# A change to a kernel

A Trainium2 kernel in Tile for eight cores. Each change is traced through the code before it is run; then its result is given, and at the end why.

## The inputs

From the reference program:

~~~python
kernel_name = 'mk_flamingo_gated_d2_seqx_r8_1dc51c'
~~~

The reference program's inputs, by name, type and shape, before any split over the cores:

~~~text
x: bfloat16 [4, 256, 128]
ctx_1024: bfloat16 [4, 256, 128]
g_xattn: bfloat16 [2]
g_ffn: bfloat16 [2]
L0_xattn_Wq: bfloat16 [128, 128]
L0_xattn_Wk: bfloat16 [128, 128]
L0_xattn_Wv: bfloat16 [128, 128]
L0_xattn_gru_wih: bfloat16 [384, 128]
L0_xattn_gru_whh: bfloat16 [384, 128]
L0_xattn_gru_bih: bfloat16 [384]
L0_xattn_gru_bhh: bfloat16 [384]
L0_xattn_slot_norm_w: bfloat16 [128]
L0_xattn_input_norm_w: bfloat16 [128]
L0_ffn_gate_w: bfloat16 [8, 128]
L0_ffn_We: bfloat16 [8, 128, 128]
L1_xattn_Wq: bfloat16 [128, 64]
L1_xattn_bq: bfloat16 [64]
L1_xattn_Wk: bfloat16 [128, 64]
L1_xattn_bk: bfloat16 [64]
L1_xattn_Wv: bfloat16 [128, 64]
L1_xattn_bv: bfloat16 [64]
L1_xattn_Wo: bfloat16 [1024, 128]
L1_xattn_bo: bfloat16 [128]
L1_ffn_W1: bfloat16 [8, 128, 512]
L1_ffn_b1: bfloat16 [8, 512]
L1_ffn_W2: bfloat16 [8, 512, 128]
L1_ffn_b2: bfloat16 [8, 128]
L1_ffn_Wr: bfloat16 [128, 8]
L1_ffn_br: bfloat16 [8]
~~~

## The kernel

This version passes the check below.

~~~python
import concourse.bass as bass
from concourse import mybir
from concourse.masks import make_identity
F32 = mybir.dt.float32
BF = mybir.dt.bfloat16
ALU = mybir.AluOpType
AF = mybir.ActivationFunctionType
AX = mybir.AxisListType
def input_shard_spec():
    return {
        "x": (("core_a", "core_b"), None, None),
        "ctx_1024": (("core_a", "core_b"), None, None),
    }
def bf16_of(v):
    import ml_dtypes
    return float(ml_dtypes.bfloat16(v))
def kernel(tc, ins, outs):
    nc = tc.nc
    V, S, G, PE, SY = nc.vector, nc.scalar, nc.gpsimd, nc.tensor, nc.sync
    out = outs[0]
    with tc.sbuf_pool(name="sb", bufs=1) as sb, tc.psum_pool(name="ps", bufs=1) as ps:
        cnt = [0]
        def T(shape, dt=F32, name=None):
            cnt[0] += 1
            return sb.tile(shape, dt, name=name or f"t{cnt[0]}")
        def P(tag, shape=(128, 512), dt=F32):
            cnt[0] += 1
            return ps.tile(list(shape), dt, tag=tag, name=f"p{cnt[0]}")
        def row(name):
            return ins[name].rearrange("(o d) -> o d", o=1)
        def col(name):
            return ins[name].rearrange("(d o) -> d o", o=1)
        with tc.manual_schedule():
            xs = T([128, 2, 128], BF, "xs")
            cs = T([128, 2, 128], BF, "cs")
            wk = T([128, 128], BF, "wk")
            wq = T([128, 128], BF, "wq")
            wv = T([128, 128], BF, "wv")
            wih = T([128, 3, 128], BF, "wih")
            whh = T([128, 3, 128], BF, "whh")
            swb = T([128, 2], BF, "swb")
            bn = T([128, 128], BF, "bn")
            gt = T([128, 4], BF, "gt")
            gw = T([8, 128], BF, "gw")
            we = T([128, 8, 128], BF, "we")
            wq1 = T([128, 64], BF, "wq1")
            wk1 = T([128, 64], BF, "wk1")
            wv1 = T([128, 64], BF, "wv1")
            bqkv = T([64, 3], BF, "bqkv")
            wo = T([128, 8, 128], BF, "wo")
            bo0 = T([128, 128], BF, "bo0")
            wr = T([128, 8], BF, "wr")
            br0 = T([128, 8], BF, "br0")
            b14 = T([128, 8, 128], BF, "b14")
            b2 = T([128, 128], BF, "b2")
            w3b = T([128, 128], BF, "w3b")
            w1 = T([128, 8, 512], BF, "w1")
            w2 = T([128, 8, 4, 128], BF, "w2")
            zt = T([128, 256], BF, "zt")
            def warm(n, bank):
                p = P(bank, (128, 256))
                for _ in range(n):
                    PE.matmul(p[:], lhsT=zt[:, 0:128], rhs=zt[:], start=True, stop=True)
            stx = T([128, 9], F32, "stx")
            dum = T([128, 1], F32, "dum")
            dum2 = T([128, 1], F32, "dum2")
            ident = T([128, 128], BF, "ident")
            identf = T([128, 128], F32, "identf")
            mh = T([128, 4], F32, "mh")
            eps2 = T([128, 128], BF, "eps2")
            half0 = T([128, 128], BF, "half0")
            one0 = T([128, 128], BF, "one0")
            ones2 = T([128, 2], BF, "ones2")
            ghb = T([128, 384], BF, "ghb")
            blk = T([128, 4, 128], BF, "blk")
            ehi = bf16_of(1e-6)
            SY.dma_start(out=xs[:], in_=ins["x"][0].rearrange("(p t) d -> p t d", t=2))
            S.dma_start(out=cs[:], in_=ins["ctx_1024"][0].rearrange("(p t) d -> p t d", t=2))
            V.memset(zt[:], 0.0)
            V.memset(ident[:], 1.0)
            warm(1, "s0")
            halft = PE.snap((PE.partition_id() % 2) * 128)
            warm(6, "s0")
            halfv = V.snap(V.partition_id() % 2)
            G.affine_select(out=ident[:], in_=ident[:], compare_op=ALU.is_equal, fill=0.0, base=0, pattern=[[-1, 128]], channel_multiplier=1)
            G.memset(dum[:], 0.0)
            G.memset(mh[:], -0.5)
            G.dma_start(out=swb[:, 0:1], in_=col("L0_xattn_slot_norm_w"))
            SY.dma_start(out=wk[:], in_=ins["L0_xattn_Wk"][:, :])
            S.dma_start(out=wq[:], in_=ins["L0_xattn_Wq"][:, :])
            SY.dma_start(out=swb[:, 1:2], in_=col("L0_xattn_input_norm_w"))
            S.dma_start(out=wv[:], in_=ins["L0_xattn_Wv"][:, :])
            SY.dma_start(out=wih[:], in_=ins["L0_xattn_gru_wih"].rearrange("(t p) d -> p t d", p=128))
            G.dma_start(out=whh[:], in_=ins["L0_xattn_gru_whh"].rearrange("(t p) d -> p t d", p=128))
            S.activation(dum2[:], dum[:], AF.Exp)
            V.memset(ghb[:], 0.0)
            V.memset(stx[:, 6:8], 0.0)
            V.memset(stx[:, 8:9], 128e-5)
            SY.dma_start(out=ghb[0:1, 0:256], in_=row("L0_xattn_gru_bih")[:, 0:256])
            SY.dma_start(out=ghb[32:33, :], in_=row("L0_xattn_gru_bhh"))
            SY.dma_start(out=bn[:], in_=row("L0_xattn_gru_bih")[:, 256:384].broadcast_to([128, 128]))
            SY.dma_start(out=gt[:, 0:2], in_=row("g_xattn").broadcast_to([128, 2]))
            SY.dma_start(out=gt[:, 2:4], in_=row("g_ffn").broadcast_to([128, 2]))
            SY.dma_start(out=we[:], in_=ins["L0_ffn_We"].rearrange("e d m -> d e m"))
            SY.dma_start(out=gw[:], in_=ins["L0_ffn_gate_w"][:, :])
            for i, (w, b) in enumerate((("q", wq1), ("k", wk1), ("v", wv1))):
                SY.dma_start(out=b[:], in_=ins["L1_xattn_W" + w][:, :])
                SY.dma_start(out=bqkv[:, i : i + 1], in_=col("L1_xattn_b" + w))
            SY.dma_start(out=wo[:], in_=ins["L1_xattn_Wo"].rearrange("(j p) d -> p j d", p=128))
            SY.dma_start(out=wr[:], in_=ins["L1_ffn_Wr"][:, :])
            def rpow(o, i):
                n = i.shape[1]
                G.tensor_tensor(o, i, mh[:, 0:n], op=ALU.pow)
            st = T([128, 2, 6], F32, "st")
            mv = T([128, 2, 2], F32, "mv")
            junk = T([128, 256], F32, "junk")
            pv = T([128, 6], F32, "pv")
            pr = T([128, 6], F32, "pr")
            xc = T([128, 2, 128], BF, "xc")
            xcT = T([128, 256], BF, "xcT")
            ctxT = T([128, 256], BF, "ctxT")
            swf = T([128, 2], F32, "swf")
            cen = T([128, 128], BF, "cen")
            m1 = T([128, 128], BF, "m1")
            g = T([128, 256], BF, "g")
            ctxw = T([128, 256], BF, "ctxw")
            wvT = T([128, 128], BF, "wvT")
            vcT = T([128, 256], BF, "vcT")
            wihT = T([128, 384], BF, "wihT")
            vp = T([128, 2, 384], BF, "vp")
            whhT = T([128, 384], BF, "whhT")
            dr = T([128, 2, 128], BF, "dr")
            th = T([128, 4], F32, "th")
            thh = T([128, 2], F32, "thh")
            thd = T([128, 128], F32, "thd")
            H = T([128, 2, 128], F32, "H0")
            HT = T([128, 256], BF, "HT0")
            hh = T([128, 128], F32, "hh")
            for t in range(2):
                V.bn_stats(st[:, t, :], xs[:, t, :])
            pc = P("t0", (128, 2, 128), BF)
            for t in range(2):
                PE.transpose(pc[:, t, :], cs[:, t, :], ident[:])
            for t in range(2):
                V.bn_aggr(mv[:, t, :], st[:, t, :])
            def ttr_c(t):
                V.tensor_tensor_reduce(out=junk[:, t * 128 : t * 128 + 128], in0=cs[:, t, :], in1=cs[:, t, :], scale=1 / 128, scalar=1e-6, op0=ALU.mult, op1=ALU.add, accum_out=pv[:, 4 + t : 5 + t])
            V.tensor_scalar(xc[:, 0, :], xs[:, 0, :], mv[:, 0, 0:1], None, op0=ALU.subtract)
            V.tensor_scalar(pv[:, 0:2], mv[:, :, 1], 1.0 + 1e-6, 1e-11, op0=ALU.mult, op1=ALU.add)
            V.tensor_scalar(pv[:, 2:4], mv[:, :, 1], 0.25, 0.25e-5, op0=ALU.mult, op1=ALU.add)
            G.memset(ones2[:], 1.0)
            rpow(pr[:, 0:4], pv[:, 0:4])
            V.tensor_scalar(xc[:, 1, :], xs[:, 1, :], mv[:, 1, 0:1], None, op0=ALU.subtract)
            ttr_c(0)
            V.tensor_copy(swf[:, 1:2], swb[:, 1:2])
            V.tensor_scalar(ctxw[:], pc[:].rearrange("p a b -> p (a b)"), swf[:, 1:2], None, op0=ALU.mult)
            ttr_c(1)
            V.tensor_scalar(swf[:, 0:1], swb[:, 0:1], 128.0 ** -0.5, None, op0=ALU.mult)
            rpow(pr[:, 4:6], pv[:, 4:6])
            warm(2, "s0")
            pm = P("a0", (128, 128))
            PE.matmul(pm[:], lhsT=wk[:], rhs=wq[:], start=True, stop=True)
            S.copy(m1[:], pm[:])
            S.copy(identf[:], ident[:])
            px = P("t1", (128, 2, 128), BF)
            for t in range(2):
                PE.transpose(px[:, t, :], xc[:, t, :], ident[:])
            S.copy(ctxT[:], pc[:].rearrange("p a b -> p (a b)"))
            V.tensor_copy(xcT[:], px[:].rearrange("p a b -> p (a b)"))
            warm(2, "s0")
            pg = []
            for mt in range(2):
                p = P(("a1", "s1")[mt], (128, 128))
                PE.matmul(p[:], lhsT=m1[:], rhs=ctxw[:, mt * 128 : mt * 128 + 128], start=True, stop=True)
                pg.append(p)
            pwv = P("g0", (128, 128), BF)
            PE.transpose(pwv[:], wv[:], ident[:])
            def row_bcast(rs, tag):
                rp = P(tag, (128, 256))
                for t in range(2):
                    PE.transpose(rp[:, t * 128 : t * 128 + 128], rs[:, t : t + 1].to_broadcast([128, 128]), identf[:])
                return rp
            rp = row_bcast(pr, "g1")
            S.activation(g[:, 0:128], pg[0][:], AF.Copy, scale=swf[:, 0:1])
            S.copy(wvT[:], pwv[:])
            rbc = T([128, 256], F32, "rbc0")
            S.copy(rbc[:], rp[:])
            V.tensor_scalar(g[:, 128:256], pg[1][:], swf[:, 0:1], None, op0=ALU.mult)
            def scores(HT, halves):
                sp = [P(("g" if halves else "s") + str(i), (128, 256)) for i in range(2)]
                if halves:
                    for k in range(2):
                        for mt in range(2):
                            PE.matmul(sp[mt][:, k * 128 : k * 128 + 128], lhsT=g[:, mt * 128 : mt * 128 + 128], rhs=HT[:, k * 128 : k * 128 + 128], start=True, stop=True)
                else:
                    for mt in range(2):
                        PE.matmul(sp[mt][:], lhsT=g[:, mt * 128 : mt * 128 + 128], rhs=HT[:], start=True, stop=True)
                return sp
            for t in range(2):
                V.tensor_scalar(dr[:, t, :], ident[:], pr[:, 2 + t : 3 + t], None, op0=ALU.mult)
            sp = scores(xcT, False)
            pvc = P("a1", (128, 256))
            PE.matmul(pvc[:], lhsT=wvT[:], rhs=ctxw[:], start=True, stop=True)
            ph = P("t1", (128, 2, 128))
            for t in range(2):
                PE.matmul(ph[:, t, :], lhsT=xc[:, t, :], rhs=dr[:, t, :], start=True, stop=True)
            pw = P("a0", (128, 2, 128), BF)
            for t in range(2):
                PE.transpose(pw[:, t, :], wih[:, t, :], ident[:])
            pwn = P("g1", (128, 128), BF)
            PE.transpose(pwn[:], wih[:, 2, :], ident[:])
            S.copy(vcT[:], pvc[:])
            S.copy(HT[:], ph[:].rearrange("p a b -> p (a b)"))
            S.copy(wihT[:, 256:384], pwn[:])
            S.activation(wihT[:, 0:256], pw[:].rearrange("p a b -> p (a b)"), AF.Copy, scale=0.5)
            pwh = P("g0", (128, 3, 128), BF)
            for t in range(3):
                PE.transpose(pwh[:, t, :], whh[:, t, :], ident[:])
            for t in range(2):
                G.tensor_scalar(H[:, t, :], xc[:, t, :], pr[:, 2 + t : 3 + t], 0.0, op0=ALU.mult, op1=ALU.add)
            G.tensor_scalar(hh[:], H[:, 0, :], 0.5, 0.0, op0=ALU.mult, op1=ALU.add)
            G.tensor_scalar(cen[:], ident[:], 1.0, -1.0 / 128, op0=ALU.mult, op1=ALU.add)
            G.memset(half0[:], 0.0)
            G.memset(eps2[:], 0.0)
            G.memset(half0[0:1, :], 0.5)
            G.memset(half0[32:33, :], 0.5)
            G.memset(eps2[0:1, :], ehi)
            G.memset(eps2[32:33, :], 1e-6 - ehi)
            G.memset(one0[:], 0.0)
            G.memset(one0[0:1, :], 1.0)
            G.memset(bo0[:], 0.0)
            G.memset(br0[:], 0.0)
            G.memset(b14[:], 0.0)
            G.memset(b2[:], 0.0)
            G.memset(w3b[:], 0.0)
            SY.dma_start(out=bo0[0:1, :], in_=row("L1_xattn_bo"))
            SY.dma_start(out=br0[0:1, :], in_=row("L1_ffn_br"))
            SY.dma_start(out=b14[0:4, :, :], in_=ins["L1_ffn_b1"].rearrange("e (c h) -> c e h", c=4))
            SY.dma_start(out=b2[0:8, :], in_=ins["L1_ffn_b2"][:, :])
            SY.dma_start(out=w1[:], in_=ins["L1_ffn_W1"].rearrange("e d h -> d e h"))
            SY.dma_start(out=w2[:], in_=ins["L1_ffn_W2"].rearrange("e (c p) d -> p e c d", p=128))
            W = {}
            def late_small():
                gs = T([8, 1])
                V.tensor_reduce(gs[:], gw[:], axis=AX.X, op=ALU.add)
                ident2 = T([128, 64], BF, "ident2")
                V.tensor_tensor(ident2[:], ident[:, 0:64], ident[:, 64:128], op=ALU.add)
                V.tensor_scalar(gs[:], gs[:], 1.0 / 128, None, op0=ALU.mult)
                W["ident2"], W["gs"] = ident2, gs
            def late_pool():
                bf32 = T([64, 3])
                G.tensor_copy(bf32[:], bqkv[:])
                G.tensor_scalar(thh[:, 0:1], th[:, 0:1], 0.25, 0.0, op0=ALU.mult, op1=ALU.add)
                G.tensor_scalar(thh[:, 1:2], th[:, 0:1], -0.5, 0.0, op0=ALU.mult, op1=ALU.add)
                bqb = T([64, 128], BF, "bqb")
                G.tensor_scalar(bqb[:], bqkv[:, 0:1].to_broadcast([64, 128]), 0.125, 0.0, op0=ALU.mult, op1=ALU.add)
                W["bf32"], W["bqb"] = bf32, bqb
                G.tensor_scalar(thd[:], identf[:], thh[:, 1:2], 0.0, op0=ALU.mult, op1=ALU.add)
            def late_small2():
                gwc = T([8, 128])
                V.tensor_scalar(gwc[:], gw[:], W["gs"][:, 0:1], None, op0=ALU.subtract)
                W["gwc"] = gwc
            wec = T([128, 8, 128], BF, "wec")
            wecf = wec[:].rearrange("p e m -> p (e m)")
            W["wecf"] = wecf
            def late_g0():
                wef = we[:].rearrange("p e m -> p (e m)")
                W["pe"] = [P(f"a{i}") for i in range(2)]
                for i in range(2):
                    if i == 1:
                        yield
                    PE.matmul(W["pe"][i][:], lhsT=cen[:], rhs=wef[:, i * 512 : i * 512 + 512], start=True, stop=True)
            def late_e0(pvp):
                V.tensor_copy(wecf[:, 0:512], W["pe"][0][:])
                for t in range(2):
                    S.activation(vp[:, t, :], pvp[t][:], AF.Copy, scale=pr[:, 4 + t : 5 + t])
            def late_g1():
                pk = P("a0")
                for i, w in enumerate((wk1, wv1)):
                    PE.matmul(pk[0:64, i * 256 : i * 256 + 256], lhsT=w[:], rhs=ctxT[:], start=True, stop=True)
                yield
                po = P("a1")
                PE.matmul(po[:, 0:8], lhsT=W["gwc"][:], rhs=identf[0:8, 0:8], start=True, stop=True)
                PE.matmul(po[0:64, 256:384], lhsT=wq1[:], rhs=ident[:], start=True, stop=True)
                for j in range(8):
                    PE.matmul(po[0:64, 128:256], lhsT=W["ident2"][:], rhs=wo[:, j, :], start=j == 0, stop=j == 7)
                W["pk"], W["po"] = pk, po
            kT = T([64, 256], BF, "kT")
            vT = T([64, 256], BF, "vT")
            gwT = T([128, 8], F32, "gwT")
            wos = T([64, 128], BF, "wos")
            wqT = T([64, 128], BF, "wqT")
            ak = T([128, 256], BF, "ak")
            bqk = T([128, 256], F32, "bqk")
            v1 = T([128, 2, 128], BF, "v1")
            def late_e1():
                pk, po = W["pk"], W["po"]
                for i, dst in ((0, kT), (1, vT)):
                    S.activation(dst[:], pk[0:64, i * 256 : i * 256 + 256], AF.Identity, bias=W["bf32"][:, i + 1 : i + 2])
                qs = T([64, 1])
                V.tensor_reduce(qs[:], po[0:64, 256:384], axis=AX.X, op=ALU.add)
                V.tensor_copy(gwT[:], po[:, 0:8])
                V.tensor_scalar(qs[:], qs[:], 1.0 / 128, None, op0=ALU.mult)
                V.tensor_copy(wos[:], po[0:64, 128:256])
                V.tensor_scalar(wqT[:], po[0:64, 256:384], qs[:, 0:1], 0.125, op0=ALU.subtract, op1=ALU.mult)
            def late_g2():
                pa = P("a0", (128, 2, 256))
                PE.matmul(pa[:, 0, :], lhsT=wqT[:], rhs=kT[:], start=True, stop=True)
                PE.matmul(pa[:, 1, :], lhsT=W["bqb"][:], rhs=kT[:], start=True, stop=True)
                yield
                pb = P("a1", (128, 2, 128))
                for t in range(2):
                    PE.matmul(pb[:, t, :], lhsT=one0[:], rhs=bo0[:], start=True, stop=False)
                    PE.matmul(pb[:, t, :], lhsT=vT[:, t * 128 : t * 128 + 128], rhs=wos[:], start=False, stop=True)
                W["pa"], W["pb"] = pa, pb
            def late_e2():
                S.copy(ak[:], W["pa"][:, 0, :])
                S.copy(bqk[:], W["pa"][:, 1, :])
                S.copy(v1[:], W["pb"][:])
            x1 = T([128, 128], F32, "x1")
            xown = T([128, 128], F32, "xown")
            hx = T([128, 128], F32, "hx")
            rs = None
            for it in range(3):
                last = it == 2
                tiles = [0] if last else [0, 1]
                nt = len(tiles)
                if it > 0:
                    ss = T([128, 2], F32, f"ss{it}")
                    rs = T([128, 2], F32, f"rs{it}")
                    for t in range(2):
                        V.tensor_tensor_reduce(out=junk[:, t * 128 : t * 128 + 128], in0=H[:, t, :], in1=H[:, t, :], scale=1 / 128, scalar=4e-6, op0=ALU.mult, op1=ALU.add, accum_out=ss[:, t : t + 1])
                    rpow(rs[:], ss[:])
                    if not last:
                        G.tensor_scalar(hh[:], H[:, 0, :], 0.5, 0.0, op0=ALU.mult, op1=ALU.add)
                        late_pool()
                    HT = T([128, 256], BF, f"HT{it}")
                    for t in range(2):
                        p = P(f"t{t}", (128, 128))
                        PE.transpose(p[:], H[:, t, :], identf[:])
                        S.copy(HT[:, t * 128 : t * 128 + 128], p[:])
                    scp = scores(HT, True)
                    sp = [T([128, 256], F32, f"sp{it}{i}") for i in range(2)]
                    for i in range(2):
                        S.copy(sp[i][:], scp[i][:])
                    if it == 1:
                        late_e0(pvp)
                        late_small()
                    else:
                        Hown = T([128, 128], F32, "Hown")
                        V.tensor_copy(Hown[:], H[:, bass.ds(halfv, 1), :].rearrange("p a b -> p (a b)"))
                        V.tensor_copy(xown[:], xs[:, bass.ds(halfv, 1), :].rearrange("p a b -> p (a b)"))
                        V.tensor_scalar(hx[:], Hown[:], thh[:, 0:1], None, op0=ALU.mult)
                        late_e1()
                    V.tensor_copy(junk[:, 0:1], sp[0][:, 0:1])
                    warm((3, 3, 0)[it], "t1")
                    rbc = row_bcast(rs, "t0")
                def own(ap, t):
                    return ap[:, bass.ds(halft, 128)] if last else ap[:, t * 128 : t * 128 + 128]
                ssb = T([128, 2, 256], F32, f"ssb{it}")
                E = T([128, 2, 256], BF, f"E{it}")
                sm = T([128, 2], F32, f"sm{it}")
                rb = T([128, 2], BF, f"rb{it}")
                mx = T([128, 2], F32, f"mx{it}")
                nmx = T([128, 2], F32, f"nmx{it}")
                v2 = T([128, 2, 384], BF, f"v2{it}")
                for mt in range(2):
                    V.tensor_tensor_reduce(out=ssb[:, mt, :], in0=sp[mt][:], in1=rbc[:], scale=pr[:, 4 + mt : 5 + mt], scalar=-3.0e38, op0=ALU.mult, op1=ALU.max, accum_out=mx[:, mt : mt + 1])
                    V.tensor_scalar(nmx[:, mt : mt + 1], mx[:, mt : mt + 1], -1.0, None, op0=ALU.mult)
                    S.activation(E[:, mt, :], ssb[:, mt, :], AF.Exp, bias=nmx[:, mt : mt + 1], accum_out=sm[:, mt : mt + 1])
                if it == 0:
                    V.tensor_scalar(whhT[:], pwh[:].rearrange("p a b -> p (a b)"), 0.25, None, op0=ALU.mult)
                    pvp = []
                    for t in range(2):
                        p = P(f"s{t}", (128, 384))
                        PE.matmul(p[:], lhsT=vcT[:, t * 128 : t * 128 + 128], rhs=wihT[:], start=True, stop=True)
                        pvp.append(p)
                ghp = []
                for t in tiles:
                    p = P(f"a{t}", (128, 384))
                    PE.matmul(p[:], lhsT=half0[:], rhs=ghb[:], start=True, stop=False)
                    ghp.append(p)
                for t in tiles:
                    PE.matmul(ghp[t][:], lhsT=own(HT, t), rhs=whhT[:], start=False, stop=True)
                gxp = [P(f"g{t}", (128, 256)) for t in tiles]
                den = P("t0", (128, 2))
                PE.matmul(den[:], lhsT=eps2[:], rhs=ones2[:], start=True, stop=False)
                if it > 0:
                    warm(5, "t1")
                ghz = T([128, 2, 256], BF, f"ghz{it}")
                ghn = T([128, 2, 128], F32, f"ghn{it}")
                def gh_evict():
                    for t in tiles:
                        S.copy(ghz[:, t, :], ghp[t][:, 0:256])
                    for t in tiles:
                        S.copy(ghn[:, t, :], ghp[t][:, 256:384])
                rd = T([128, 2], F32, f"rd{it}")
                dd = T([128, 2, 128], BF, f"dd{it}")
                def dens(mt):
                    for t in tiles:
                        PE.matmul(den[:, t : t + 1], lhsT=own(E[:, mt, :], t), rhs=rb[:, mt : mt + 1], start=False, stop=mt == 1 and t == tiles[-1])
                gxn = {}
                def gxn_mm(t):
                    gxn[t] = P(("t1", "t0")[t], (128, 128))
                    PE.matmul(gxn[t][:], lhsT=dd[:, t, :], rhs=bn[:], start=True, stop=False)
                    for mt in range(2):
                        PE.matmul(gxn[t][:], lhsT=own(E[:, mt, :], t), rhs=v2[:, mt, 256:384], start=False, stop=False)
                rbf = T([128, 2], F32, f"rbf{it}")
                for mt in range(2):
                    if it == 0:
                        V.reciprocal(rbf[:, mt : mt + 1], sm[:, mt : mt + 1])
                    with nc.allow_low_precision(reason="bf16 matmul operand"):
                        V.reciprocal(rb[:, mt : mt + 1], sm[:, mt : mt + 1])
                    if it == 0 and mt == 0:
                        rcb = T([128, 1], F32, "rcb")
                        V.tensor_tensor(rcb[:], pr[:, 4:5], rbf[:, 0:1], op=ALU.mult)
                        S.activation(v2[:, 0, 0:256], pvp[0][:, 0:256], AF.Copy, scale=rcb[:, 0:1])
                        V.tensor_copy(junk[:, 0:1], pvp[1][:, 0:1])
                    elif it == 0:
                        V.tensor_scalar(v2[:, mt, 0:256], pvp[mt][:, 0:256], pr[:, 4 + mt : 5 + mt], rbf[:, mt : mt + 1], op0=ALU.mult, op1=ALU.mult)
                    else:
                        V.tensor_scalar(v2[:, mt, :], vp[:, mt, :], rb[:, mt : mt + 1], None, op0=ALU.mult)
                gh_evict()
                dens(0)
                dens(1)
                for t in tiles:
                    V.tensor_scalar(dd[:, t, :], ident[:], den[:, t : t + 1], None, op0=ALU.mult)
                    if t == 0:
                        V.reciprocal(rd[:, 0:nt], den[:, 0:nt])
                    PE.matmul(gxp[t][:], lhsT=own(E[:, 0, :], t), rhs=v2[:, 0, 0:256], start=True, stop=False)
                for t in tiles:
                    PE.matmul(gxp[t][:], lhsT=own(E[:, 1, :], t), rhs=v2[:, 1, 0:256], start=False, stop=False)
                    PE.matmul(gxp[t][:], lhsT=dd[:, t, :], rhs=ghz[:, t, :], start=False, stop=True)
                if it == 0:
                    for mt in range(2):
                        V.tensor_scalar(v2[:, mt, 256:384], pvp[mt][:, 256:384], pr[:, 4 + mt : 5 + mt], rbf[:, mt : mt + 1], op0=ALU.mult, op1=ALU.mult)
                for t in tiles:
                    gxn_mm(t)
                if it == 1:
                    late_small2()
                late = (late_g0, late_g1, late_g2)[it]()
                if last:
                    next(late)
                tz = T([128, 2, 256], F32, f"tz{it}")
                zH = T([128, 2, 128], F32, f"zH{it}")
                zz = T([128, 2, 128], F32, f"zz{it}")
                nn = T([128, 2, 128], F32, f"nn{it}")
                tt = T([128, 2, 128], BF, f"tt{it}")
                mm = T([128, 2, 128], F32, f"mm{it}")
                for k in range(2):
                    for t in tiles:
                        sl = slice(k * 128, k * 128 + 128)
                        S.activation(tz[:, t, sl], gxp[t][:, sl], AF.Tanh, scale=rd[:, t : t + 1])
                for t in tiles:
                    V.scalar_tensor_tensor(tt[:, t, :], tz[:, t, 0:128], 1.0, ghn[:, t, :], op0=ALU.add, op1=ALU.mult)
                for t in tiles:
                    PE.matmul(gxn[t][:], lhsT=dd[:, t, :], rhs=tt[:, t, :], start=False, stop=True)
                    S.activation(nn[:, t, :], gxn[t][:], AF.Tanh, scale=rd[:, t : t + 1])
                for _ in late:
                    pass
                if it == 0:
                    S.copy(wecf[:, 512:1024], W["pe"][1][:])
                    S.activation(th[:], gt[:], AF.Tanh)
                if last:
                    late_e2()
                    V.scalar_tensor_tensor(zz[:, 0, :], tz[:, 0, 128:256], 1.0, hx[:], op0=ALU.add, op1=ALU.mult)
                    V.tensor_tensor(zH[:, 0, :], zz[:, 0, :], xown[:], op=ALU.add)
                    V.scalar_tensor_tensor(mm[:, 0, :], tz[:, 0, 128:256], 1.0, nn[:, 0, :], op0=ALU.subtract, op1=ALU.mult)
                    px1 = P("s1", (128, 128))
                    PE.matmul(px1[:], lhsT=zH[:, 0, :], rhs=identf[:], start=True, stop=False)
                    PE.matmul(px1[:], lhsT=mm[:, 0, :], rhs=thd[:], start=False, stop=True)
                    V.scalar_tensor_tensor(x1[:], mm[:, 0, :], thh[:, 1:2], zH[:, 0, :], op0=ALU.mult, op1=ALU.add)
                else:
                    G.tensor_scalar(zz[:, 1, :], tz[:, 1, 128:256], 0.5, 0.5, op0=ALU.mult, op1=ALU.add)
                    G.tensor_tensor(zH[:, 1, :], zz[:, 1, :], H[:, 1, :], op=ALU.mult)
                    V.scalar_tensor_tensor(zH[:, 0, :], tz[:, 0, 128:256], 1.0, hh[:], op0=ALU.add, op1=ALU.mult)
                    Hn = T([128, 2, 128], F32, f"H{it + 1}")
                    for t in tiles:
                        V.scalar_tensor_tensor(mm[:, t, :], tz[:, t, 128:256], 1.0, nn[:, t, :], op0=ALU.subtract, op1=ALU.mult)
                    for t in tiles:
                        V.tensor_tensor(Hn[:, t, :], zH[:, t, :], mm[:, t, :], op=ALU.subtract)
                    H = Hn
                    if it == 0:
                        G.memset(blk[:], 1.0)
                    if it == 1:
                        G.affine_select(out=blk[:], in_=blk[:], compare_op=ALU.is_equal, fill=0.0, base=0, pattern=[[-1, 4], [0, 128]], channel_multiplier=1)
            ec = T([128, 1], F32, "ec")
            G.memset(ec[:], 2.718281828459045)
            blkf = blk[:].rearrange("p c t -> p (c t)")
            def stats(x, name):
                mv = T([128, 2], F32, name + "m")
                r = T([128, 1], F32, name + "r")
                V.bn_stats(stx[:, 0:6], x[:])
                V.bn_aggr(mv[:], stx[:])
                rpow(r[:], mv[:, 1:2])
                return mv[:, 0:1], r
            p = px1
            warm(3, "s0")
            _, r1 = stats(x1, "l1")
            f1 = T([128, 1], F32, "f1")
            G.tensor_tensor(f1[:], r1[:], th[:, 2:3], op=ALU.mult)
            x1Tf = T([128, 128], F32, "x1Tf")
            S.copy(x1Tf[:], p[:])
            x1Tb = T([128, 128], BF, "x1Tb")
            S.copy(x1Tb[:], p[:])
            lgp = P("t1", (128, 8))
            PE.matmul(lgp[:], lhsT=x1Tf[:], rhs=gwT[:], start=True, stop=True)
            yp = []
            cuts = ((0, 256, "g0"), (256, 640, "g1"), (640, 1024, "s0"))
            for a, b, tag in cuts:
                p = P(tag)
                PE.matmul(p[:, 0 : b - a], lhsT=x1Tb[:], rhs=wecf[:, a:b], start=True, stop=True)
                yp.append(p)
            ys = T([128, 8, 128], BF, "ys")
            ysf = ys[:].rearrange("p e m -> p (e m)")
            m8 = T([128, 8], F32, "m8")
            d0 = T([128, 8], F32, "d0")
            e0 = T([128, 8], F32, "e0")
            me = T([128, 8], F32, "me")
            sw0 = T([128, 1], F32, "sw0")
            S.copy(ysf[:, 0:256], yp[0][:, 0:256])
            V.max(m8[:], lgp[:])
            V.tensor_scalar(d0[:], lgp[:], m8[:, 0:1], None, op0=ALU.subtract)
            S.copy(dum2[:], r1[:])
            S.activation(e0[:], d0[:], AF.Exp, scale=r1[:, 0:1])
            V.tensor_copy(ysf[:, 256:640], yp[1][:, 0:384])
            V.scalar_tensor_tensor(me[:], lgp[:], m8[:, 1:2], e0[:], op0=ALU.is_ge, op1=ALU.mult, accum_out=sw0[:])
            S.copy(ysf[:, 640:1024], yp[2][:, 0:384])
            warm(6, "a0")
            dg = T([128, 8, 128], BF, "dg")
            p = P("t0", (128, 128))
            rw0 = T([128, 1], F32, "rw0")
            for e in (0, 4, 1, 2, 5, 3, 6, 7):
                if e == 3:
                    V.reciprocal(rw0[:], sw0[:])
                if e < 4:
                    V.tensor_scalar(dg[:, e, :], ident[:], me[:, e : e + 1], None, op0=ALU.mult)
                elif e < 6:
                    G.tensor_scalar(dg[:, e, :], ident[:], me[:, e : e + 1], 0.0, op0=ALU.mult, op1=ALU.add)
                else:
                    S.activation(dg[:, e, :], ident[:], AF.Copy, scale=me[:, e : e + 1])
            for i, e in enumerate((0, 6, 1, 4, 2, 7, 5, 3)):
                PE.matmul(p[:], lhsT=dg[:, e, :], rhs=ys[:, e, :], start=i == 0, stop=i == 7)
            fac0 = T([128, 1], F32, "fac0")
            V.tensor_tensor(fac0[:], rw0[:], f1[:], op=ALU.mult)
            x2 = T([128, 128], F32, "x2")
            V.scalar_tensor_tensor(x2[:], p[:], fac0[:, 0:1], x1[:], op0=ALU.mult, op1=ALU.add)
            warm(2, "a0")
            p = P("t0", (128, 128))
            PE.transpose(p[:], x2[:], identf[:])
            warm(2, "a0")
            _, r2v = stats(x2, "l2")
            x2T = T([128, 128], BF, "x2T")
            S.copy(x2T[:], p[:])
            p = P("s0", (128, 256))
            PE.matmul(p[:], lhsT=x2T[:], rhs=ak[:], start=True, stop=True)
            warm(10, "a0")
            s2 = T([128, 256], F32, "s2")
            V.scalar_tensor_tensor(s2[:], p[:], r2v[:, 0:1], bqk[:], op0=ALU.mult, op1=ALU.add)
            nm2 = T([128, 1], F32, "nm2")
            V.tensor_reduce(nm2[:], s2[:], axis=AX.X, op=ALU.max, negate=True)
            pb = T([128, 2, 128], BF, "pb")
            sm2 = T([128, 1], F32, "sm2")
            S.activation(pb[:].rearrange("p a b -> p (a b)"), s2[:], AF.Exp, bias=nm2[:, 0:1], accum_out=sm2[:])
            dum3 = T([128, 1], F32, "dum3")
            S.activation(dum3[:], sm2[:], AF.Gelu)
            pT = T([128, 256], BF, "pT")
            ap_ = P("s1", (128, 128))
            pps = [P(f"t{i}", (128, 128), BF) for i in range(2)]
            for t in range(2):
                PE.transpose(pps[t][:], pb[:, t, :], ident[:])
            ra = T([128, 1], F32, "ra")
            V.reciprocal(ra[:], sm2[:])
            for t in range(2):
                V.tensor_copy(pT[:, t * 128 : t * 128 + 128], pps[t][:])
                PE.matmul(ap_[:], lhsT=pT[:, t * 128 : t * 128 + 128], rhs=v1[:, t, :], start=t == 0, stop=t == 1)
            V.tensor_tensor(ra[:], ra[:], th[:, 1:2], op=ALU.mult)
            x3 = T([128, 128], F32, "x3")
            V.scalar_tensor_tensor(x3[:], ap_[:], ra[:, 0:1], x2[:], op0=ALU.mult, op1=ALU.add)
            hps = []
            def hbias(e, tag):
                hp = P(tag)
                PE.matmul(hp[:], lhsT=b14[:, e, :], rhs=blkf, start=True, stop=False)
                hps.append(hp)
            for e in range(7):
                hbias(e, ("a0", "a1", "g0", "g1", "s0", "s1", "t1")[e])
            m3v, r3 = stats(x3, "l3")
            xc3 = T([128, 128], BF, "xc3")
            V.tensor_scalar(xc3[:], x3[:], m3v, None, op0=ALU.subtract)
            dr3 = T([128, 128], BF, "dr3")
            V.tensor_scalar(dr3[:], ident[:], r3[:, 0:1], None, op0=ALU.mult)
            p = P("t0", (128, 128))
            PE.matmul(p[:], lhsT=xc3[:], rhs=dr3[:], start=True, stop=True)
            xnT = T([128, 128], BF, "xnT")
            S.copy(xnT[:], p[:])
            lg2 = P("t0", (128, 8))
            def up(e):
                for c in range(4):
                    PE.matmul(hps[e][:, c * 128 : c * 128 + 128], lhsT=w1[:, e, c * 128 : c * 128 + 128], rhs=xnT[:], start=False, stop=c == 3)
            hTs = {}
            def gelu(e, cut=512):
                hT = T([128, 512], BF, f"hT{e}")
                for a, b in ((0, cut), (cut, 512)):
                    if a < b:
                        S.activation(hT[:, a:b], hps[e][:, a:b], AF.Gelu)
                hTs[e] = hT
            n8 = T([128, 8], F32, "n8")
            d2 = T([128, 1], F32, "d2")
            ed = T([128, 1], F32, "ed")
            k1 = T([128, 8], F32, "k1")
            k2 = T([128, 8], F32, "k2")
            mg = T([128, 8], F32, "mg")
            sw = T([128, 1], F32, "sw")
            rw = T([128, 1], F32, "rw")
            w3 = T([128, 8], F32, "w3")
            w3T = T([128, 128], BF, "w3T")
            PE.matmul(lg2[:], lhsT=one0[:], rhs=br0[:], start=True, stop=False)
            PE.matmul(lg2[:], lhsT=xnT[:], rhs=wr[:], start=False, stop=True)
            up(0)
            gelu(0, 256)
            V.max(n8[:], lg2[:])
            V.tensor_tensor(d2[:], n8[:, 1:2], n8[:, 0:1], op=ALU.subtract)
            G.tensor_tensor(ed[:], ec[:], d2[:], op=ALU.pow)
            V.tensor_scalar(k1[:], lg2[:], n8[:, 0:1], None, op0=ALU.is_ge)
            V.scalar_tensor_tensor(k2[:], lg2[:], n8[:, 1:2], k1[:], op0=ALU.is_ge, op1=ALU.subtract)
            V.scalar_tensor_tensor(mg[:], k2[:], ed[:, 0:1], k1[:], op0=ALU.mult, op1=ALU.add, accum_out=sw[:])
            V.reciprocal(rw[:], sw[:])
            V.tensor_scalar(w3[:], mg[:], rw[:, 0:1], th[:, 3:4], op0=ALU.mult, op1=ALU.mult)
            G.tensor_copy(w3b[:, 0:8], w3[:])
            ytiles = {}
            def y(e, tag):
                ytiles[e] = P(tag, (128, 128))
                for c in range(4):
                    PE.matmul(ytiles[e][:], lhsT=hTs[e][:, c * 128 : c * 128 + 128], rhs=w2[:, e, c, :], start=c == 0, stop=c == 3)
            acc = {0: x3, 1: None}
            def accum(e):
                a = T([128, 128], F32, f"x4_{e}")
                k = e % 2
                if acc[k] is None:
                    V.tensor_scalar(a[:], ytiles[e][:], w3[:, e : e + 1], None, op0=ALU.mult)
                else:
                    V.scalar_tensor_tensor(a[:], ytiles[e][:], w3[:, e : e + 1], acc[k][:], op0=ALU.mult, op1=ALU.add)
                acc[k] = a
            for e in range(1, 4):
                up(e)
                gelu(e)
            up(4)
            gelu(4)
            hbias(7, "t0")
            y(0, "a0")
            accum(0)
            up(5)
            gelu(5)
            y(1, "a1")
            up(6)
            gelu(6)
            pw3 = P("a0", (128, 128), BF)
            PE.transpose(pw3[:], w3b[:], ident[:])
            accum(1)
            V.tensor_copy(w3T[:], pw3[:])
            y(2, "g0")
            accum(2)
            up(7)
            gelu(7, 384)
            pb2 = P("a1", (128, 128))
            PE.matmul(pb2[:], lhsT=w3T[:], rhs=b2[:], start=True, stop=True)
            a = T([128, 128], F32, "x4_b")
            V.tensor_tensor(a[:], acc[0][:], pb2[:], op=ALU.add)
            acc[0] = a
            y(3, "g1")
            accum(3)
            y(4, "s0")
            accum(4)
            y(5, "s1")
            accum(5)
            y(6, "t1")
            accum(6)
            y(7, "a0")
            accum(7)
            x4 = T([128, 128], BF, "x4")
            V.tensor_tensor(x4[:], acc[0][:], acc[1][:], op=ALU.add)
        every = [sb.tile([32, 8, 128], BF, name=f"every{i}") for i in range(4)]
        with tc.collective(replica_groups=[list(range(8))], shared_outs=[e[:] for e in every], sems=4) as cc:
            for i in range(4):
                cc.remote_dma_broadcast_einops(every[i][:], x4[i * 32 : i * 32 + 32, :], remote_sem=cc.sems[i], repeat="R p f -> S p R f")
            for i in range(4):
                cc.wait_inc(cc.sems[i], 16, acquire=[every[i][:]])
        for i in range(4):
            (SY, G, S, SY)[i].dma_start(out=out[:, i * 64 : i * 64 + 64, :].rearrange("b (p h) f -> p b h f", h=2), in_=every[i][:].rearrange("p (b h) f -> p b h f", h=2))
~~~

## The check

Each version is built for the chip and then run in the instruction-level simulator with its race detector on. The run must end, and the outputs must be finite and agree with the reference within bounds. A version can fail by a data race, a semaphore race, a deadlock, NaN or inf, wrong values, a read of memory that it has not written, or a refusal by the build. The simulator fills memory that was never written with NaN and refuses most reads of bytes that still belong to an earlier tile. Tile gives a tile its slot at its first write; tiles of one tag take their slots in the order in which the code first writes them, while other ready work may be reordered; a deadlock over slots is found when the kernel is built.

## Change 1, to the kernel above

~~~diff
--- before.py
+++ after.py
@@ -133,7 +133,9 @@
             th = T([128, 4], F32, "th")
             thh = T([128, 2], F32, "thh")
             thd = T([128, 128], F32, "thd")
-            H = T([128, 2, 128], F32, "H0")
+            Hs = [T([128, 2, 132], F32, f"H{i}") for i in range(3)]
+            H = Hs[0][:, :, 0:128]
+            sqj = T([128, 132], F32, "sqj")
             HT = T([128, 256], BF, "HT0")
             hh = T([128, 128], F32, "hh")
             for t in range(2):
@@ -231,6 +233,8 @@
             G.memset(bo0[:], 0.0)
             G.memset(br0[:], 0.0)
             G.memset(b14[:], 0.0)
+            for i in (1, 2):
+                G.memset(Hs[i][:, 0, 128:129], (128 * 4e-6) ** 0.5)
             G.memset(b2[:], 0.0)
             G.memset(w3b[:], 0.0)
             SY.dma_start(out=bo0[0:1, :], in_=row("L1_xattn_bo"))
@@ -328,17 +332,20 @@
                 if it > 0:
                     ss = T([128, 2], F32, f"ss{it}")
                     rs = T([128, 2], F32, f"rs{it}")
-                    for t in range(2):
-                        V.tensor_tensor_reduce(out=junk[:, t * 128 : t * 128 + 128], in0=H[:, t, :], in1=H[:, t, :], scale=1 / 128, scalar=4e-6, op0=ALU.mult, op1=ALU.add, accum_out=ss[:, t : t + 1])
+                    S.activation(sqj[:, 0:129], Hs[it][:, 0, 0:129], AF.Square, scale=128.0 ** -0.5, accum_out=ss[:, 0:1])
+                    V.tensor_tensor_reduce(out=junk[:, 0:128], in0=H[:, 1, :], in1=H[:, 1, :], scale=1 / 128, scalar=4e-6, op0=ALU.mult, op1=ALU.add, accum_out=ss[:, 1:2])
                     rpow(rs[:], ss[:])
                     if not last:
                         G.tensor_scalar(hh[:], H[:, 0, :], 0.5, 0.0, op0=ALU.mult, op1=ALU.add)
-                        late_pool()
                     HT = T([128, 256], BF, f"HT{it}")
                     for t in range(2):
                         p = P(f"t{t}", (128, 128))
                         PE.transpose(p[:], H[:, t, :], identf[:])
                         S.copy(HT[:, t * 128 : t * 128 + 128], p[:])
+                    if it == 1:
+                        S.activation(th[:], gt[:], AF.Tanh)
+                        S.copy(wecf[:, 512:1024], W["pe"][1][:])
+                        late_pool()
                     scp = scores(HT, True)
                     sp = [T([128, 256], F32, f"sp{it}{i}") for i in range(2)]
                     for i in range(2):
@@ -458,9 +465,6 @@
                     S.activation(nn[:, t, :], gxn[t][:], AF.Tanh, scale=rd[:, t : t + 1])
                 for _ in late:
                     pass
-                if it == 0:
-                    S.copy(wecf[:, 512:1024], W["pe"][1][:])
-                    S.activation(th[:], gt[:], AF.Tanh)
                 if last:
                     late_e2()
                     V.scalar_tensor_tensor(zz[:, 0, :], tz[:, 0, 128:256], 1.0, hx[:], op0=ALU.add, op1=ALU.mult)
@@ -474,7 +478,7 @@
                     G.tensor_scalar(zz[:, 1, :], tz[:, 1, 128:256], 0.5, 0.5, op0=ALU.mult, op1=ALU.add)
                     G.tensor_tensor(zH[:, 1, :], zz[:, 1, :], H[:, 1, :], op=ALU.mult)
                     V.scalar_tensor_tensor(zH[:, 0, :], tz[:, 0, 128:256], 1.0, hh[:], op0=ALU.add, op1=ALU.mult)
-                    Hn = T([128, 2, 128], F32, f"H{it + 1}")
+                    Hn = Hs[it + 1][:, :, 0:128]
                     for t in tiles:
                         V.scalar_tensor_tensor(mm[:, t, :], tz[:, t, 128:256], 1.0, nn[:, t, :], op0=ALU.subtract, op1=ALU.mult)
                     for t in tiles:
@@ -518,11 +522,11 @@
             e0 = T([128, 8], F32, "e0")
             me = T([128, 8], F32, "me")
             sw0 = T([128, 1], F32, "sw0")
-            S.copy(ysf[:, 0:256], yp[0][:, 0:256])
             V.max(m8[:], lgp[:])
             V.tensor_scalar(d0[:], lgp[:], m8[:, 0:1], None, op0=ALU.subtract)
             S.copy(dum2[:], r1[:])
             S.activation(e0[:], d0[:], AF.Exp, scale=r1[:, 0:1])
+            S.copy(ysf[:, 0:256], yp[0][:, 0:256])
             V.tensor_copy(ysf[:, 256:640], yp[1][:, 0:384])
             V.scalar_tensor_tensor(me[:], lgp[:], m8[:, 1:2], e0[:], op0=ALU.is_ge, op1=ALU.mult, accum_out=sw0[:])
             S.copy(ysf[:, 640:1024], yp[2][:, 0:384])
~~~

### Trace

1. Hunks in order.
 - H0 becomes a list `Hs` of three [128, 2, 132] F32 tiles. `H` becomes a view of columns 0:128, and a scratch `sqj` [128, 132] is added.
 - Pool memsets column 128 of half 0 in `Hs[1]` and `Hs[2]`.
 - For it = 1, 2 the half-0 sum of squares moves from Vector to a Scalar Square with `accum_out=ss[:, 0:1]`. Half 1 stays on Vector.
 - `late_pool`, the `th` Tanh and the `wecf[:, 512:1024]` copy (bank a1) move to it = 1, after the HT copies. The last two leave the end of it = 0.
 - `Hn` becomes a view of `Hs[it + 1]`.
 - The copy `ysf[:, 0:256]` (bank g0) moves after `e0` on Scalar.

2. Are the three H tiles the right ones in each trip?
 - At it = 0, `H = Hs[0][:, :, 0:128]` is written by `G.tensor_scalar(H[:, t, :], xc...)`. The end of that trip fills `Hn = Hs[1][:, :, 0:128]`, and `H = Hn`.
 - At it = 1 the Square reads `Hs[it]`, which is `Hs[1]`, the same tile as `H`. The end fills `Hs[2]`.
 - At it = 2 it reads `Hs[2]`, and no `Hn` is made because that trip takes the `last` branch. Index 3 is never asked for.

3. Does the Square read an unwritten byte?
 - It reads `Hs[it][:, 0, 0:129]`, 129 columns of half 0.
 - Columns 0 to 127 come from `V.tensor_tensor(Hn[:, t, :], zH..., mm...)` with t = 0. Both halves are in `tiles` on trips 0 and 1.
 - Column 128 comes from `G.memset(Hs[i][:, 0, 128:129], ...)` for i = 1, 2, issued in the prologue.
 - Columns 129 to 131, and column 128 of half 1, are read by nothing: every other reader goes through the 128-wide view. `Hs[0]` has no column 128 written, but no Square runs at it = 0.

4. Is the value the same?
 - The old form was sum(H²)/128 + 4e-6, with 4e-6 as the reduction's initial scalar.
 - In the new form each element is (H·128^-0.5)², so the sum gives sum(H²)/128. The extra column holds (128·4e-6)^0.5 = 0.022627, and (0.022627)²/128 = 4e-6. The result matches.
 - The Trainium skill's page on ScalarE activation LUTs gives Square a budget of 1 ULP, and says the function is applied to scale·in + bias. The error is far below the bf16 work around it.
 - The accumulator output adds results along the free dimension, and the kernel already relies on that for `sm` with Exp.

5. Operands of the Square: F32 SBUF in and out, output 129 of `sqj`'s 132 columns, input 129 wide, equal shapes. The scale is an immediate. `ss[:, 0:1]` is written by Scalar and `ss[:, 1:2]` by Vector, and `rpow(rs[:], ss[:])` on Pool reads both columns, so it gets a dependency on each. `sqj` is touched only by Scalar, has no reader and is rewritten at it = 2; Tile tracks that overwrite.

6. Could the Square race with the Pool memset or the Vector subtracts? These are accesses to tiles, so the tracked read-after-write gives Scalar a wait on both Pool and Vector. The memset and the Vector subtract touch disjoint bytes of `Hs[1]`. Whether tracking is by tile or by bytes, the memset comes earlier in program order and waits for no later work.

7. Is `th` written before it is read? `late_pool` reads `th[:, 0:1]` in two Pool instructions and uses `thh[:, 1:2]` for `thd`. In the new text `S.activation(th[:], gt[:], AF.Tanh)` stands two lines above `late_pool()`, inside the same `if it == 1`. The other readers of `th` (`f1`, `ra`, `w3`) are all after the loop. Readers of `late_pool`'s products are `hx` (it = 2), `late_e1` (it = 2), `late_g2` (it = 2), `thd` and `x1`. All are later than it = 1.

8. Does bank a1 stay held past another user?
 - `W["pe"][1]` is `P("a1")`, written at it = 0 by the exhausted `late_g0`. Its only reader is now `S.copy(wecf[:, 512:1024], W["pe"][1][:])` at it = 1.
 - PSUM tags written in between: t0, t1 for the H transposes. After it: g0, g1 in `scores`, then t1 and t0 for the warm-up and row broadcast.
 - The next a1 tile is `ghp` for t = 1 at it = 1, after `scores` and `row_bcast`. The a1 copy precedes it in the code.
 - The a0 half is read by `late_e0`, also before `ghp`. Consumers of `wecf` are the `yp` matmuls after the loop.

9. Can the new order form a cycle at it = 1?
 - Scalar: Square (needs `Hs[1]`), two HT copies (need PE transposes, which need `H` and the t0/t1 banks), Tanh, a1 copy, then the `sp` copies (need the score matmuls, which need HT and g0/g1).
 - Pool: `rpow` (needs Square and the Vector reduce), `hh`, `late_pool` (needs Tanh).
 - PE: transposes, scores, warm-up, `row_bcast` (needs `rs`).
 - Nothing ahead of Tanh on Scalar needs a Pool result later than `rpow`, and the Square needs only the old memset. Both t banks were last used as `gxn` at it = 0, read by `nn` earlier on Scalar, which precedes `Hn`. The chain is acyclic.
 - Pool work after `late_pool` in that trip starts with `zz`, which needs `tz`, downstream of everything above.

10. Does the `ysf` move block anything? Scalar becomes `x1Tf`, `x1Tb`, `dum2` (needs `r1`), `e0` (needs `d0` on Vector), `ysf` 0:256. Vector runs `max`, `d0`, the g1 copy, `me` (needs `e0`). `d0` needs only `lgp` from PE. Bank g0 is released later, but its next writer is `hbias(2, "g0")`, far below. The `dg` matmuls read `ys` after all three copies.

11. Is a view legal wherever a tile was used before? `H[:, t, :]` on a view slices an access pattern, as `own(E[:, mt, :], t)` does. The one special reader is `H[:, bass.ds(halfv, 1), :].rearrange("p a b -> p (a b)")` at it = 2. Its middle step is now 132 with count 1, where it was 128. The question is whether merging a count-1 dimension is refused because 132 is not 128. With count 1 the step is never taken, so the merged run is 128 contiguous elements and the offset is `halfv`·132, within the tile. How the builder treats a size-1 group is not printed, and the Trainium skill does not say; a residual refusal risk remains. The later-dimension step of 132 stays inside the partition's row of 264, which agrees with the SBUF page's rule that partitions come from dim 0 alone.

12. Space: the H tiles grow by 96 bytes per partition and `sqj` adds 528. The growth is small.

13. Weighing: no data, order or slot fault was found. The riskiest new access is the Square's read of column 128, which the Pool memset over `for i in (1, 2)` closes. The only open doubt is the size-1 merge of the strided view, a possible build refusal. The forecast is that the version will pass.

Verdict before the run: it passes the check (chance of passing: 83 in 100).

### Result

The version passed the check.

## Why change 1 passed

A near version read memory that it had not written, or went out of bounds:

~~~text
concourse.bass_interp.WorkerFailure: Worker process crashed during simulation: 1 (exit code 1), 2 (exit code 1), 3 (exit code 1), 4 (exit code 1), 5 (exit code 1), 6 (exit code 1), 7 (exit code 1), 8 (exit code 1)
Worker 1 raised RuntimeError: Attempt to read data for sbuf tensor th_205 (id: 63) accessed memory that's uninitialized
(The other workers' errors are in this exception's `raised`, and on stderr.)
~~~

From that version to this one:

~~~diff
--- before.py
+++ after.py
@@ -338,5 +338,4 @@
                     if not last:
                         G.tensor_scalar(hh[:], H[:, 0, :], 0.5, 0.0, op0=ALU.mult, op1=ALU.add)
-                        late_pool()
                     HT = T([128, 256], BF, f"HT{it}")
                     for t in range(2):
@@ -347,4 +346,5 @@
                         S.activation(th[:], gt[:], AF.Tanh)
                         S.copy(wecf[:, 512:1024], W["pe"][1][:])
+                        late_pool()
                     scp = scores(HT, True)
                     sp = [T([128, 256], F32, f"sp{it}{i}") for i in range(2)]
~~~

The move of the `th` Tanh is where this change could most easily have broken. The original wrote `th` at the end of trip 0, so `late_pool()` in trip 1 found it filled. The change writes it in trip 1 with `S.activation(th[:], gt[:], AF.Tanh)`, and `late_pool()` now stands two lines below, inside `if it == 1`. Tile orders a read after a write that the code has already issued, so the Pool reads wait for Scalar.

The near version left `late_pool()` under `if not last`, ahead of the Tanh in the same trip. No write of `th` had been issued by then, so there was nothing to wait for. The message says `th_205` "accessed memory that's uninitialized". The reader is likely `G.tensor_scalar(thh[:, 0:1], th[:, 0:1], ...)`, the first use of `th` in `late_pool`; the message names the tensor, not the instruction. That a read of unwritten memory fails is the check's rule.

The other new read, column 128 in the Square, is covered by `G.memset(Hs[i][:, 0, 128:129], (128 * 4e-6) ** 0.5)` for i = 1, 2. Scaled and squared, it adds 4e-6 once, the old initial scalar.

On a chip. No chip run of this version is shown, and a pass in the simulator leaves that open.

The trace in hindsight. The forecast was right. Step 7 decided it: it checked that the Tanh precedes `late_pool()` in the same trip, and that the products of `late_pool` are used later. The near run turns on exactly that order. Step 13 ranked column 128 as the riskiest access instead; that access is real and closed, but it is not the one the near version got wrong. One detail of step 7 is wrong, without effect: it lists `thd` among readers that are all later than it = 1, but `thd` reads `thh[:, 1:2]` inside `late_pool` itself, in trip 1, after the write of `thh`; only its own reader, the `px1` matmul, is in trip 2. The result settles the doubt in step 11: the `Hown` rearrange over a count-1 dimension with step 132 was accepted by the build. It also settles, for the simulator, the acyclic order argued in step 9.

To carry over. When a producer is moved from the end of one loop trip into the next, check that each helper called in that trip which reads the buffer stands below the producer's new place, since a read issued ahead of the write gets no wait for it.
